# A change to a kernel

A Trainium2 kernel in raw Bass. Each change is traced through the code before it is run; then its result is given, and at the end why.

## The inputs

From the reference program:

~~~python
kernel_name = 'mk_conv_preact_d4_conv_nchw512_r2_067964'
~~~

The reference program's inputs, by name, type and shape:

~~~text
x: float32 [256, 256, 7, 7]
L0_conv_labels: int32 [256]
L0_conv_weight: float32 [42871, 256, 1, 1]
L0_conv_bias: float32 [42871]
L1_conv_w_qkv: float32 [768, 256, 1, 1]
L1_conv_w_dw: float32 [768, 1, 5, 5]
L1_conv_w_pw: float32 [768, 16, 1, 1]
L1_conv_w_proj: float32 [256, 512, 1, 1]
L1_conv_bn_gamma: float32 [256]
L1_conv_bn_beta: float32 [256]
L1_conv_bn_mean: float32 [256]
L1_conv_bn_var: float32 [256]
L2_conv_weight: float32 [1, 32, 1, 1]
L2_conv_bias: float32 [1, 32, 1, 1]
L2_conv_one: float32 [1, 32, 1]
L2_conv_zero: float32 [1, 32, 1]
L2_conv_theta: float32 [1, 2, 1, 1]
L2_conv_scale: float32 [1]
L3_conv_Wq: float32 [32, 256]
L3_conv_Wk: float32 [32, 256]
L3_conv_Wv: float32 [256, 256]
L3_conv_gamma: float32 [1]
~~~

## The kernel

This version passes the check below. Parts that the changes do not touch are left out, as marked.

~~~python
C = 256
HW = 7
S = HW * HW
NB = 16
YB = HW * NB
COLS = S * NB
HALF = COLS // 2
KT = C // 128
GS = 8
D = 16
MT = 6
TAPS = 5
PR = 2 * S
HC = 4
VC = 2 * D + 1
# ... lines 16 to 22 stand in the diff
    eng.sem_inc(met, 1)
def setup_phase(nc, bass, mybir, ins, W, n_classes):
    from contextlib import ExitStack
    f32, i32 = mybir.dt.float32, mybir.dt.int32
    ALU = mybir.AluOpType
    AX = mybir.AxisListType
    ctx = ExitStack()
    with ctx:
        def sb(name, shape, dt=f32):
            return ctx.enter_context(nc.sbuf_tensor(name, shape, dt))
        def ps(name, shape):
            return ctx.enter_context(nc.psum_tensor(name, shape, f32))
        def sem(name):
            return ctx.enter_context(nc.semaphore(name))
# ... lines 37 to 59 left out
        loaded, labels_in = sem("loaded"), sem("labels_in")
        step = sem("step_v")
        ranked, found, turned = sem("ranked"), sem("found"), sem("turned")
        first_ok, place_ok, index_ok = sem("first_ok"), sem("place_ok"), sem("index_ok")
        gathered = sem("gathered")
        bn_rooted, bn_eps = sem("bn_rooted"), sem("bn_eps")
        loads = [
            (W["w_qkv"][:, :, :], ins["w_qkv"]), (W["w_proj"][:, :, :], ins["w_proj"]),
            (W["wv"][:, :, :], ins["wv"]), (W["wqk"][:, :, :], ins["wqk"]),
            (W["mask8"][:, :], ins["c_mask8"]), (W["mask_vo"][:, :], ins["c_mask_vo"]),
# ... lines 70 to 79 left out
        def _(sp):
            sp.dma_start(lab_row_i[:, :], ins["labels"].partition_broadcast(128)).then_inc(labels_in, 16)
            sp.dma_start(lab_col_i[:, :], ins["labels_by_row"]).then_inc(labels_in, 16)
            for dst, src in loads:
                sp.dma_start(dst, src).then_inc(loaded, 16)
            sp.wait_ge(loaded, 16 * len(loads))
        @block.vector
        def _(v):
# ... lines 88 to 99 left out
            link(v.tensor_tensor(same[:, :, :], same[:, :, :], earlier[:, :, :], ALU.mult))
            link(v.tensor_reduce(dups[:, :], same[:, :, :], AX.X, ALU.add))
# ... lines 102 to 104 left out
            for t in range(KT):
                v.tensor_scalar(place[:, t, :], iota[:, :], rank[:, t:t + 1], first[:, t:t + 1],
                                ALU.is_equal, ALU.mult).then_inc(place_ok, 1)
            v.wait_ge(found, 1)
            link(v.tensor_copy(uniq[:, :], p_uniq[:, :]))
            link(v.tensor_scalar(negative[:, :], uniq[:, :], 0.0, float(n_classes), ALU.is_lt, ALU.mult))
            link(v.tensor_tensor(wrapped[:, :], uniq[:, :], negative[:, :], ALU.add))
# ... lines 112 to 114 left out
            link(v.tensor_tensor(W["bn_scale"][:, :], bn_std[:, :], bn[:, 0, :], ALU.mult))
            link(v.tensor_tensor(bn_t[:, :], bn[:, 2, :], W["bn_scale"][:, :], ALU.mult))
            link(v.tensor_tensor(W["bn_shift"][:, :], bn[:, 1, :], bn_t[:, :], ALU.subtract))
# ... lines 118 to 120 left out
        def _(pe):
            pe.wait_ge(first_ok, 1)
            for u in range(KT):
                for t in range(KT):
                    mm = pe.matmul(p_rank[:, u:u + 1], greater[:, t, 128 * u:128 * u + 128],
                                   first[:, t:t + 1], start=(t == 0), stop=(t == KT - 1))
            mm.then_inc(ranked, 1)
            pe.wait_ge(place_ok, KT)
            for u in range(KT):
                for t in range(KT):
                    mm = pe.matmul(p_uniq[:, u:u + 1], place[:, t, 128 * u:128 * u + 128],
                                   lab_col[:, t:t + 1], start=(t == 0), stop=(t == KT - 1))
            mm.then_inc(found, 1)
            pe.wait_ge(gathered, 64)
            for u in range(KT):
                for t in range(KT):
                    mm = pe.transpose(p_w[:, t, 128 * u:128 * u + 128],
                                      rows[:, u, 128 * t:128 * t + 128], W["ident"][:, :])
            mm.then_inc(turned, 1)
        @block.gpsimd
        def _(pool):
            pool.wait_ge(loaded, 16 * len(loads))
            pool.tensor_scalar(bn_t[:, :], bn[:, 3, :], 1e-5, None, ALU.add).then_inc(bn_eps, 1)
# ... lines 144 to 153 left out
def layer_one_phase(nc, bass, mybir, ins, W, dram, chunks):
# ... lines 155 to 158 left out
    AX = mybir.AxisListType
    ctx = ExitStack()
    qt, agg, xpart, x2_out = dram
    with ctx:
        def sb(name, shape):
            return ctx.enter_context(nc.sbuf_tensor(name, shape, f32))
        def ps(name):
            return ctx.enter_context(nc.psum_tensor(name, [128, 512], f32))
        def sem(name):
            return ctx.enter_context(nc.semaphore(name))
        TW = KT * COLS
# ... lines 170 to 175 stand in the diff
        agg_out = sb("agg_out", [128, 2, DB_CH, PR])
        pwbd = sb("pwbd", [128, MT, 128])
        o = sb("o", [128, 2, 2, COLS])
        qr = sb("qr", [128, 4, 2 * PR])
        kT = sb("kT", [PR, 2, 2, 128])
        vT = sb("vT", [PR, 2, 2, 2, HC, VC])
        vk = sb("vk", [128, 2, 2, 2, VO])
# ... lines 183 to 189 stand in the diff
        std = sb("std", [128, KT * NB])
        root = sb("root", [128, KT * NB])
        error = sb("error", [128, KT * NB])
        p_qkv = [ps("p_qkv0"), ps("p_qkv1")]
        p_turn, p_vk, p_out, p_dw = ps("p_turn"), ps("p_vk"), ps("p_out"), ps("p_dw")
        p_g = [ps("p_g0"), ps("p_g1")]
        out_of = p_out[:, :].rearrange("p (r n) -> p r n", r=2)
        turned_of = p_turn[:, :].rearrange("p (r n) -> p r n", r=2)
        def tiles(ap):
            return ap.rearrange("p (t n) -> p t n", n=COLS)
        xa = [tiles(half_a[:, 0:TW]), tiles(half_a[:, TW:2 * TW])]
        z = [tiles(half_a[:, 2 * TW:3 * TW]), tiles(z_odd[:, :])]
        y = tiles(half_a[:, 3 * TW:4 * TW])
        raw = half_b[0:PR, :].rearrange("r (e w n) -> r e w n", e=2, w=8)
        ag = [tiles(half_a[:, 0:MT * COLS]), tiles(half_b[:, 0:MT * COLS])]
        x_in = [sem("x_in0"), sem("x_in1")]
        xb_in = [sem("xb_in0"), sem("xb_in1")]
        xb_st = [sem("xb_st0"), sem("xb_st1")]
        raw_st = [sem("raw_st0"), sem("raw_st1")]
        qd_in = [sem("qd_in0"), sem("qd_in1")]
        tw_in = [sem("tw_in0"), sem("tw_in1")]
# ... lines 211 to 218 stand in the diff
        k_ok, v_ok = sem("k_ok"), sem("v_ok")
        vk_mm, vk_ev, out_mm, den_ok, rden_ok, on_ok = sem("vk_mm"), sem("vk_ev"), sem("out_mm"), sem("den_ok"), sem("rden_ok"), sem("on_ok")
        ot_mm, o_ev, xb_ok = sem("ot_mm"), sem("o_ev"), sem("xb_ok")
        dw_mm, dw_ev = sem("dw_mm"), sem("dw_ev")
        def by_image(ap):
            return ap.rearrange("p t (b s) -> p t b s", b=NB)
        def over_positions(ap):
            return ap.unsqueeze(3).to_broadcast([128, KT, NB, S])
        def wait(eng, s, count):
            if count > 0:
                eng.wait_ge(s, count)
        UN = 8
# ... lines 231 to 237 stand in the diff
            first, last = FILL_RANGE[F // FILLS]
            return first + (F % FILLS) * (last - first + 1) // FILLS
        fills = {}
        for F in range(2 * FILLS):
            fills.setdefault(step_of_fill(F), []).append(F)
# ... lines 243 to 281 stand in the diff
            wait(pe, qr_ok, G)
            wait(pe, o_ev, G - 3)
            for pr in range(2):
                mm = pe.transpose(p_turn[:, PR * pr:PR * pr + PR], raw[:, e, 2 * w2 + pr, 0:128], W["ident"][0:PR, 0:PR])
            mm.then_inc(q_mm, 1)
        def pe_pointwise(pe, G):
            c, e, w2 = (G - GA) // UN, G % UN // 4, G % 4
            if G == GA:
                pe.wait_ge(pw_in, 16)
# ... lines 291 to 300 stand in the diff
                w = 2 * w2 + pr
                for j in range(2):
                    m = 3 * e + 1 + j
# ... lines 304 to 309 stand in the diff
            pe.wait_ge(v_ok, 2 * (G + 1))
            wait(pe, vk_ev, 2 * G)
            for pr in range(2):
                for c in range(HC):
                    mm = pe.matmul(p_vk[32 * c:32 * c + 32, 2 * VC * pr:2 * VC * pr + 2 * VC],
                                   kT[:, G % 2, pr, 32 * c:32 * c + 32], vT[:, G % 2, pr, :, c, :],
                                   start=True, stop=True)
            mm.then_inc(vk_mm, 1)
        def pe_out(pe, G):
            pe.wait_ge(vk_ev, 2 * (G + 1))
            pe.wait_ge(qr_ok, G + 1)
            wait(pe, on_ok, G)
            for pr in range(2):
                for i in range(2):
                    at = PR * pr + S * i
                    mm = pe.matmul(out_of[64 * i:64 * i + S, pr, 0:VO], qr[:, G % 4, at:at + S], vk[:, G % 2, pr, i, :],
                                   start=True, stop=True)
            mm.then_inc(out_mm, 1)
        def pe_out_turn(pe, G):
            pe.wait_ge(on_ok, G + 1)
            wait(pe, o_ev, G)
            pe.wait_ge(qr_ok, min(G + 4, GT))
            for pr in range(2):
                mm = pe.transpose(turned_of[:, pr, 0:128], oN[:, G % 2, pr, :], W["ident"][:, :])
            mm.then_inc(ot_mm, 1)
        def pe_fill(pe, F):
            h, f = F // FILLS, F % FILLS
# ... lines 337 to 343 stand in the diff
            for s in range(3):
                for cp in range(2):
                    ch = DB_CH * 2 * (f // DB_FILLS) + DB_CH * cp + 3 * (f % DB_FILLS) + s
                    mm = pe.matmul(p_dw[NP * cp:NP * cp + NP, PR * s:PR * s + PR], qd[:, QB % 2, :, ch - QB_CH * qb],
                                   tw[:, SB % 2, :, 6 * (F % SB_FILLS) + 2 * s + cp, :], start=True, stop=True)
            mm.then_inc(dw_mm, 1)
        def pe_group(pe, what, n, k):
            i = turn[what, n, k]
# ... lines 352 to 362 stand in the diff
            else:
                m, h = k // 2, k % 2
                pe.wait_ge(o_ev, UN * (n + 1))
                q0 = 0 if n < chunks else 2
                for e in range(2):
                    mm = pe.matmul(bank[:, 0:HALF], W["w_proj"][:, q0 + e, 128 * m:128 * m + 128],
# ... lines 369 to 389 stand in the diff
            fill(0)
            if 0 <= g - 3 < GT:
                pe_out(pe, g - 3)
            pe_slot(pe, g, "b")
            fill(1)
            if 0 <= g - 4 < GT:
# ... lines 396 to 398 left out
        def v_k(v, G):
            e, w2 = G % UN // 4, G % 4
            v.wait_ge(raw_ev, 2 * G + 2)
            wait(v, vk_mm, G - 1)
            v.tensor_scalar(kT[:, G % 2, :, :], raw[:, e, 2 * w2:2 * w2 + 2, 128:256], 0.0, None, ALU.max).then_inc(k_ok, 1)
        def v_vk(v, G):
            v.wait_ge(vk_mm, G + 1)
            wait(v, out_mm, G - 1)
            dst = vk[:, G % 2, :, :, :].rearrange("p r i n -> p (r i) n")
            src = p_vk[:, 0:4 * VC].rearrange("p (k n) -> p k n", k=4)
            v.tensor_tensor(dst[:, :, 0:128].rearrange("p k (c n) -> p k c n", c=HC),
                            src[:, :, 0:2 * D].unsqueeze(2).to_broadcast([128, 4, HC, 2 * D]),
                            W["mask_vo"][:, 0:128].rearrange("p (c n) -> p c n", c=HC).unsqueeze(1).to_broadcast([128, 4, HC, 2 * D]),
                            ALU.mult).then_inc(vk_ev, 1)
            v.tensor_tensor(dst[:, :, 128:VO], src[:, :, 2 * D:VC].to_broadcast([128, 4, 8]),
                            W["mask_vo"][:, 128:VO].unsqueeze(1).to_broadcast([128, 4, 8]),
                            ALU.mult).then_inc(vk_ev, 1)
        def v_norm_out(v, G):
            v.wait_ge(out_mm, G + 1)
            v.tensor_scalar(den[:, :, :], out_of[:, :, 128:VO], 1e-15, None, ALU.add).then_inc(den_ok, 1)
# ... lines 419 to 422 left out
            v.tensor_tensor(oN[:, G % 2, :, :].rearrange("p r (h d) -> p r h d", h=8),
                            out_of[:, :, 0:128].rearrange("p r (h d) -> p r h d", h=8),
                            rden[:, :, :].unsqueeze(3).to_broadcast([128, 2, 8, D]), ALU.mult).then_inc(on_ok, 1)
        def group(key):
            return p_g[turn[key] % 2]
        def v_group(v, what, n, k):
            if what == "sum":
# ... lines 430 to 451 stand in the diff
                                ALU.mult, ALU.add).then_inc(pg_read, 1)
            elif what == "scale":
                at = 2 * n + k
                flat = rstd[:, :, :].rearrange("p t b -> p (t b)")
                v.wait_ge(std_ok, at + 1)
                v.reciprocal(root[:, :], std[:, :]).then_inc(guess_ok, 1)
                v.wait_ge(guess_ok, at + 1)
                v.tensor_tensor(error[:, :], root[:, :], var[:, :], ALU.mult).then_inc(error_ok, 1)
                v.wait_ge(error_ok, 2 * at + 1)
                v.scalar_tensor_tensor(error[:, :], error[:, :], -0.5, root[:, :], ALU.mult, ALU.mult).then_inc(error_ok, 1)
# ... lines 462 to 472 stand in the diff
                cols = xa[n % 2][:, m, HALF * h:HALF * h + HALF]
                v.scalar_tensor_tensor(cols, group(("l0", n, k))[:, 0:HALF], W["b_sub"][:, m:m + 1], cols,
                                       ALU.add, ALU.add).then_inc(pg_read, 1)
            else:
                m, h = k // 2, k % 2
                v.wait_ge(pg_mm, turn["proj", n, k] + 1)
                if k == 0:
                    if n < chunks:
                        v.wait_ge(xb_ok, 2 * (n + 1))
                    else:
                        v.wait_ge(xb_in[n % 2], 16 * ((n - chunks) // 2 + 1))
                cols = xb[:, n % 2, m, HALF * h:HALF * h + HALF]
# ... lines 485 to 494 stand in the diff
            v_slot(v, g, "a")
            if 0 <= g - 2 < GT:
                v_vk(v, g - 2)
            v_slot(v, g, "b")
# ... lines 499 to 514 stand in the diff
                a.activation(vT[:, G % 2, :, i, :, 0:2 * D], src.rearrange("r q (c n) -> r q c n", c=HC), ACT.Copy,
                             scale=W["image_of"][:, i:i + 1]).then_inc(v_ok, 1)
        def a_kv_of_agg(a, G):
            a.wait_ge(pw_mm, G - GA + 1)
            src = p_qkv[G % 2][0:PR, :].rearrange("r (q n) -> r q n", q=2)
            wait(a, vk_mm, G - 1)
            a.activation(kT[:, G % 2, :, :], src[:, :, 0:128], ACT.Relu)
            a_v(a, G, src[:, :, 128:256])
        def a_q(a, G):
            a.wait_ge(q_mm, G + 1)
            wait(a, out_mm, G - 3)
            a.activation(qr[:, G % 4, :], p_turn[:, 0:2 * PR], ACT.Relu).then_inc(qr_ok, 1)
        def a_fill(a, F):
            DB = F // DB_FILLS
            a.wait_ge(dw_mm, F + 1)
            if F % DB_FILLS == 0:
                wait(a, agg_st[DB % 2], 32 * (DB // 2))
            at = 3 * (F % DB_FILLS)
            a.activation(agg_out[:, DB % 2, at:at + 3, :].rearrange("p s n -> p (s n)"), p_dw[:, 0:3 * PR],
                         ACT.Copy).then_inc(dw_ev, 1)
        def a_out(a, G):
            P, e, w2 = G // UN, G % UN // 4, G % 4
            a.wait_ge(ot_mm, G + 1)
            if G % UN == 0 and P >= 2:
                a.wait_ge(pg_mm, turn["proj", P - 2, 3] + 1)
            a.activation(o[:, P % 2, e, 2 * PR * w2:2 * PR * w2 + 2 * PR].rearrange("p (r i s) -> p r i s", r=2, i=2),
# ... lines 541 to 553 stand in the diff
            wait(a, guess_ok, at)
            a.activation(std[:, :], var[:, :], ACT.Sqrt).then_inc(std_ok, 1)
        def a_residual(a, P):
            a.wait_ge(pg_read, turn["l0", P, 3] + 1)
            wait(a, xb_st[P % 2], 16 * (P // 2))
            for m in range(KT):
                a.activation(xb[:, P % 2, m, :], xa[P % 2][:, m, :], ACT.Identity,
                             bias=W["bn_shift"][:, m:m + 1]).then_inc(xb_ok, 1)
        def a_step(a, g):
            c, u = g // UN, g % UN
            def fill(slot):
                F = fill_in(g, slot)
# ... lines 566 to 577 stand in the diff
                a.wait_ge(raw_ev, 2 * G + 2)
# ... lines 579 to 584 stand in the diff
                a_out(a, g - 4)
# ... lines 586 to 592 stand in the diff
            sp.dma_start(xa[n % 2], ins["x"][n]).then_inc(x_in[n % 2], 16)
        def sp_store_raw(sp, c, e):
            sp.wait_ge(raw_ev, 16 * c + 8 * e + 8)
            h, w0 = c // (chunks // 2), UN * (c % (chunks // 2))
            sp.dma_start(qt[h][:, w0:w0 + UN, QKV * e:QKV * e + QKV], raw[:, e, :, :]).then_inc(raw_st[e], 16)
        def sp_load_part(sp, P):
            sp.wait_ge(xb_st[P % 2], 16 * (P // 2))
            sp.dma_start(xb[:, P % 2, :, :], xpart[P - chunks]).then_inc(xb_in[P % 2], 16)
        def sp_store_part(sp, P):
# ... lines 602 to 615 stand in the diff
            for i in range(2):
                for p0, p1 in ((0, S - 1), (S - 1, S)):
                    sp.dma_start(tw[S * i + p0:S * i + p1, SB % 2, i, :, :],
                                 ins["w_toep"][p0:p1, SB_CH * sb_:SB_CH * sb_ + SB_CH, :]).then_inc(tw_in[SB % 2], 16)
        def sp_store_agg(sp, DB):
            per = FILLS // DB_FILLS
            h, db = DB // per, DB % per
            sp.wait_ge(dw_ev, DB_FILLS * (DB + 1))
            for cp in range(2):
# ... lines 625 to 636 stand in the diff
                sp.wait_ge(qr_ok, GA)
                sp.wait_ge(k_ok, GA)
# ... lines 639 to 673 stand in the diff
        block = ctx.enter_context(nc.Block())
        @block.sync
        def _(sp):
            for n in range(2):
                sp.dma_start(xa[n], ins["x"][n]).then_inc(x_in[n], 16)
            sp.dma_start(pwbd[:, :, :], ins["w_pw"]).then_inc(pw_in, 16)
# ... lines 680 to 682 left out
            for g in range(FIRST, LAST + 1):
                sp_step(sp, g)
            for b in range(2):
                sp.wait_ge(xb_st[b], 16 * chunks)
        @block.tensor
        def _(pe):
            pe.wait_ge(ones_ok, 5)
            for g in range(FIRST, LAST + 1):
                pe_step(pe, g)
        @block.vector
        def _(v):
# ... lines 694 to 699 left out
            for g in range(FIRST, LAST + 1):
                v_step(v, g)
        @block.scalar
        def _(a):
            for g in range(FIRST, LAST + 1):
# ... lines 705 to 708 left out
def gate_and_attention_phase(nc, bass, mybir, W, x2, out, ins, chunks):
# ... lines 710 to 713 left out
    AX = mybir.AxisListType
    ctx = ExitStack()
    G = C // GS
    GR = 2 * G
    BH = NB // 2
    with ctx:
        def sb(name, shape):
            return ctx.enter_context(nc.sbuf_tensor(name, shape, f32))
        def ps(name, shape):
            return ctx.enter_context(nc.psum_tensor(name, shape, f32))
        def sem(name):
            return ctx.enter_context(nc.semaphore(name))
        x2_in = sb("x2", [128, KT, COLS])
        x2_gate = sb("x2_gate", [128, KT, COLS])
        x3 = [sb("x3_0", [128, KT, COLS]), sb("x3_1", [128, KT, COLS]), sb("x3_2", [128, KT, COLS])]
        def normed(it, k):
            return x2_in if k == 0 else x3[it % 3]
        def scaled(it, k):
            return z2 if k == 0 else z3[it % 2]
        x4 = sb("x4", [128, KT, COLS])
        zc = [sb("zc2", [128, KT, COLS]), sb("zc3", [128, KT, COLS])]
        z2 = sb("z2", [128, KT, COLS])
        z3 = [sb("z3_0", [128, KT, COLS]), sb("z3_1", [128, KT, COLS])]
        sq = [sb("sq2", [128, KT, COLS]), sb("sq3", [128, KT, COLS])]
        stat = [sb("stat2", [128, KT * NB]), sb("stat3", [128, KT * NB])]
        mean = [sb("mean2", [128, KT, NB]), sb("mean3", [128, KT, NB])]
        var = [sb("var2", [128, KT * NB]), sb("var3", [128, KT * NB])]
        rstd = [sb("rstd2", [128, KT, NB]), sb("rstd3", [128, KT, NB])]
        prod = sb("prod", [128, KT, COLS])
        gapped = sb("gapped", [128, KT, COLS])
# ... lines 744 to 770 left out
        qv = sb("qv", [128, KT, NB])
        gapc = sb("gapc", [128, KT * NB])
        gapm = sb("gapm", [128, KT, NB])
# ... lines 774 to 777 left out
        f_sb = sb("f_sb", [G + 2, COLS])
        g_sb = sb("g_sb", [G + 2, COLS])
# ... lines 780 to 797 left out
        sems = {name: sem("p2_" + name) for name in names}
        def done(ins_, name):
            return ins_.then_inc(sems[name], 1)
        def wait(eng, name, count):
            if not isinstance(count, int) or count > 0:
                eng.wait_ge(sems[name], count)
        def by_image(ap):
            return ap.rearrange("p t (b s) -> p t b s", b=NB)
        def over_positions(ap):
            return ap.unsqueeze(3).to_broadcast([128, KT, NB, S])
# ... lines 808 to 820 left out
        def v_sum(v, it, k):
# ... lines 822 to 826 left out
            done(v.tensor_reduce(stat[k][:, :], by_image(normed(it, k)[:, :, :]), AX.X, ALU.add), f"sum{k + 2}")
        def v_mean(v, it, k):
            wait(v, f"g_mm{k + 2}", 2 * it + 1)
            wait(v, f"centred{k + 2}", it)
            done(v.tensor_scalar(mean[k][:, :, :].rearrange("p t b -> p (t b)"), p_wide[:, k, 0:KT * NB],
                                 1.0 / (GS * S), None, ALU.mult), f"mean{k + 2}")
        def v_centre(v, it, k):
            wait(v, f"mean{k + 2}", it + 1)
            wait(v, f"z{k + 2}", it)
            done(v.tensor_tensor(by_image(zc[k][:, :, :]), by_image(normed(it, k)[:, :, :]),
                                 over_positions(mean[k][:, :, :]), ALU.subtract), f"centred{k + 2}")
            if k == 0:
                wait(v, "gapm", it)
                done(v.scalar_tensor_tensor(gapc[:, :], stat[0][:, :], 1.0 / S,
                                            mean[0][:, :, :].rearrange("p t b -> p (t b)"),
                                            ALU.mult, ALU.subtract), "gapc")
        def v_square_sum(v, it, k):
            wait(v, f"squared{k + 2}", it + 1)
            if k == 0:
                wait(v, "gapc", it + 1)
            done(v.tensor_reduce(stat[k][:, :], by_image(sq[k][:, :, :]), AX.X, ALU.add), f"sum{k + 2}")
        def v_var(v, it, k):
            wait(v, f"g_mm{k + 2}", 2 * it + 2)
            done(v.tensor_scalar(var[k][:, :], p_wide[:, k, 0:KT * NB], 1.0 / (GS * S), 1e-5,
                                 ALU.mult, ALU.add), f"var{k + 2}")
        def v_scale(v, it, k):
# ... lines 853 to 857 left out
            done(v.tensor_tensor(by_image(scaled(it, k)[:, :, :]), by_image(zc[k][:, :, :]),
                                 over_positions(rstd[k][:, :, :]), ALU.mult), f"z{k + 2}")
# ... lines 860 to 862 left out
        def v_gap(v, it):
# ... lines 864 to 866 left out
            done(v.tensor_tensor(gapm[:, :, :].rearrange("p t b -> p (t b)"), gapc[:, :],
                                 rstd[0][:, :, :].rearrange("p t b -> p (t b)"), ALU.mult), "gapm")
        def v_hot(v, it):
            wait(v, "s_ev", it + 1)
            v_then(v, it, v.tensor_reduce(best[:, :], g_image(s_sb[:, :]), AX.X, ALU.max), "best")
# ... lines 872 to 874 left out
            v_then(v, it, v.tensor_tensor(hot[:, :], hot[:, :], countdown[:, :], ALU.mult), "counted")
            v_then(v, it, v.tensor_reduce(last[:, :], g_image(hot[:, :]), AX.X, ALU.max), "last")
            done(v.tensor_tensor(g_image(hot_exact[:, :]), g_image(hot[:, :]), g_over(last[:, :]),
                                 ALU.is_equal), "hot")
        def v_dist(v, it):
            v_then(v, it, v.tensor_scalar(idx[:, :], last[:, :], -1.0, float(S), ALU.mult, ALU.add), "idx")
            for r in range(1, HW):
                if r == 1:
                    i = v.tensor_scalar(row[:, :], idx[:, :], float(HW * r), None, ALU.is_ge)
                else:
                    i = v.scalar_tensor_tensor(row[:, :], idx[:, :], float(HW * r), row[:, :], ALU.is_ge, ALU.add)
                done(i, "row")
                wait(v, "row", (HW - 1) * it + r)
            v_then(v, it, v.scalar_tensor_tensor(col[:, :], row[:, :], -float(HW), idx[:, :],
                                                 ALU.mult, ALU.add), "col")
            for k, at in enumerate((row, col)):
                done(v.tensor_tensor(dist[:, k, :].rearrange("g (b y) -> g b y", b=BH),
                                     ruler[:, :].rearrange("g (b y) -> g b y", b=BH),
                                     at[:, :].unsqueeze(2).to_broadcast([GR, BH, HW]), ALU.subtract), "apart")
            wait(v, "apart", 2 * it + 2)
            for k in range(2):
                done(v.tensor_scalar(dist[:, k, :], dist[:, k, :], W["theta"][:, k:k + 1], None, ALU.mult), "dist")
        def v_picked(v, it):
            for t in range(KT):
                wait(v, "hot_mm", 2 * it + t + 1)
                done(v.tensor_tensor(by_half(prod[:, t, :]), by_half(z2[:, t, :]), rows_by_half(t),
                                     ALU.mult), "picked")
            wait(v, "picked", 2 * it + 2)
            v_then(v, it, v.tensor_reduce(qv[:, :, :], by_image(prod[:, :, :]), AX.X, ALU.add), "qv")
            done(v.tensor_tensor(by_image(prod[:, :, :]), by_image(z2[:, :, :]),
                                 over_positions(qv[:, :, :]), ALU.mult), "prod")
# ... lines 906 to 995 left out
        def pe_stat(pe, it, k, n):
            wait(pe, f"sum{k + 2}", 2 * it + n + 1)
            if n == 1:
                wait(pe, f"mean{k + 2}", it + 1)
            else:
                wait(pe, f"var{k + 2}", it)
# ... lines 1002 to 1007 left out
        def pe_group_sum(pe, src, name):
            for t in range(KT):
                for i in range(2):
                    mm = pe.matmul(p_group[G * i:G * i + G, 0, 0:HALF], sel[:, t, :], by_half(src[:, t, :])[:, i],
                                   start=(t == 0), stop=(t == KT - 1))
            done(mm, name)
        def pe_spread(pe, sel_rows, src, t, name):
            for i in range(2):
                mm = pe.matmul(p_rows[t][:, i, 0:HALF], sel_rows[G * i:G * i + G, t, :],
# ... lines 1017 to 1041 left out
        def pe_fg(pe, it):
            wait(pe, "z3", it + 1)
            wait(pe, "x4_ok", 2 * it - 1)
            for t in range(KT):
                for h in range(2):
                    mm = pe.matmul(p_a[2 * G * h:2 * G * h + 2 * G, 0, 0:HALF], W["wqk"][:, t, :],
                                   z3[it % 2][:, t, HALF * h:HALF * h + HALF], start=(t == 0), stop=(t == KT - 1))
            done(mm, "fg_mm")
        def pe_scores(pe, it):
            wait(pe, "fg_ev", 4 * it + 4)
            for h in range(2):
                for q in range(4):
                    f, g = (two_images(t[:, :], 4 * h + q) for t in (f_sb, g_sb))
                    mm = pe.matmul(p_a[0:PR, h, PR * q:PR * q + PR], g, f, start=True, stop=True)
                done(mm, "score_mm")
        def pe_hh(pe, it, n):
# ... lines 1058 to 1062 left out
            for q in range(2):
                for t in range(KT):
                    mm = pe.matmul(p_b[0:PR, n % 2, C * q:C * q + C], two_images(z3[it % 2][:, t, :], 2 * n + q),
                                   W["wv"][:, t, :], start=(t == 0), stop=(t == KT - 1))
                done(mm, "hh_mm")
        def pe_turn(pe, it):
            wait(pe, "probs", it + 1)
            for h in range(2):
                wait(pe, "hh_ev", 4 * it + 3 + h)
                for q in range(4):
                    mm = pe.transpose(p_b[0:PR, h, PR * q:PR * q + PR], sc[:, h, q, :], W["ident"][0:PR, 0:PR])
                done(mm, "bt_mm")
        def pe_out(pe, it, m):
            for h in range(2):
# ... lines 1077 to 1079 left out
                for q in range(4):
                    mm = pe.matmul((p_a, p_b)[m][:, h, PR * q:PR * q + PR],
# ... lines 1082 to 1112 left out
        def a_square(a, it, k):
            wait(a, f"centred{k + 2}", it + 1)
            done(a.activation(sq[k][:, :, :], zc[k][:, :, :], ACT.Square), f"squared{k + 2}")
# ... lines 1116 to 1118 left out
        def a_gap(a, it):
            wait(a, "gap_mm", it + 1)
            done(a.activation(gap_sim[:, :], p_group[0:GR, 0, 0:HALF], ACT.Copy,
                              scale=W["g_par"][:, 2:3]), "gap_ev")
# ... lines 1123 to 1176 left out
        def g_root(g, it, k):
            wait(g, f"var{k + 2}", it + 1)
# ... lines 1179 to 1226 left out
        def _(sp):
            for dst, src in loads:
                sp.dma_start(dst, src).then_inc(sems["consts"], 16)
            bodies(sp, sp_body)
            sp.wait_ge(sems["stored"], 16 * chunks)
# ... lines 1232 to 1256 left out
def program(nc, ins, out, chunks, n_classes):
# ... lines 1258 to 1262 left out
    xpart = nc.dram_tensor("x1_scratch", (chunks, 128, KT, COLS), f32, kind="Internal").ap()
    qt = nc.dram_tensor("qkv_scratch", (2, PR, NP, 3 * C), f32, kind="Internal").ap()
    agg = nc.dram_tensor("agg_scratch", (2, NP, 3 * C, PR), f32, kind="Internal").ap()
    ctx = ExitStack()
    with ctx:
        W = {}
# ... lines 1269 to 1274 left out
        ):
            W[name] = ctx.enter_context(nc.sbuf_tensor(name, shape, f32))
# ... lines 1277 to 1301 left out
def kernel(x, L0_conv_labels, L0_conv_weight, L0_conv_bias, L1_conv_w_qkv, L1_conv_w_dw, L1_conv_w_pw,
# ... lines 1303 to 1311 left out
    chunks = x.shape[0] // NB
# ... lines 1313 to 1320 left out
    w_qkv = heads(wq).reshape(3 * C, KT, 128).transpose(2, 1, 0)
    w_pw = heads(np.asarray(L1_conv_w_pw).reshape(3 * C, D)).reshape(MT, 8, D, D)
    pwbd = np.zeros((8, D, MT, 8, D), np.float32)
# ... lines 1324 to 1327 left out
    f, slot, cp = np.ogrid[0:C // 2, 0:3, 0:2]
# ... lines 1329 to 1359 left out
~~~

## The check

Each version is built for the chip and then run in the instruction-level simulator with its race detector on. The run must end, and the outputs must be finite and agree with the reference within bounds. A version can fail by a data race, a semaphore race, a deadlock, NaN or inf, wrong values, a read of memory that it has not written, or a refusal by the build. The simulator fills memory that was never written with NaN and refuses most reads of bytes that still belong to an earlier tile.

## Change 1, to the kernel above

~~~diff
--- before.py
+++ after.py
@@ -16,7 +16,8 @@
 VO = 128 + 8
 QKV = 3 * 128
 NP = 64
-QB_FILLS, SB_FILLS, DB_FILLS = 16, 4, 8
+QB_FILLS, SB_FILLS, DB_FILLS = 16, 4, 4
+QD_PARTS = 4
 QB_CH, SB_CH, DB_CH = 6 * QB_FILLS, 6 * SB_FILLS, 3 * DB_FILLS
 BIG = 1e30
 def settle(eng, met):
@@ -170,6 +171,7 @@
         half_a = sb("half_a", [128, 4 * TW])
         half_b = sb("half_b", [128, 2 * 8 * QKV])
         z_odd = sb("z_odd", [128, TW])
+        sq = sb("sq", [128, KT, COLS])
         xb = sb("xb", [128, 2, KT, COLS])
         qd = sb("qd", [PR, 2, NP, QB_CH])
         tw = sb("tw", [PR, 2, 2, SB_CH, S])
@@ -183,7 +185,7 @@
         rden = sb("rden", [128, 2, 8])
         den = sb("den", [128, 2, 8])
         oN = sb("oN", [128, 2, 2, 128])
-        stat = sb("stat", [128, KT * NB])
+        stat = sb("stat", [128, 2, KT * NB])
         mean = sb("mean", [128, KT, NB])
         var = sb("var", [128, KT * NB])
         rstd = sb("rstd", [128, KT, NB])
@@ -211,8 +213,9 @@
         agg_st = [sem("agg_st0"), sem("agg_st1")]
         ag_in = [sem("ag_in0"), sem("ag_in1")]
         pw_in, ones_ok, blank_ok = sem("pw_in"), sem("ones_ok"), sem("blank_ok")
-        summed, mean_ok, centred, squared = sem("summed"), sem("mean_ok"), sem("centred"), sem("squared")
-        rstd_ok, scaled = sem("rstd_ok"), sem("scaled")
+        summed = [sem("summed0"), sem("summed1")]
+        centred, squared = [sem("centred0"), sem("centred1")], [sem("squared0"), sem("squared1")]
+        rstd_ok, scaled = sem("rstd_ok"), [sem("scaled0"), sem("scaled1")]
         std_ok, guess_ok, error_ok = sem("std_ok"), sem("guess_ok"), sem("error_ok")
         pg_mm, pg_read = sem("pg_mm"), sem("pg_read")
         qkv_mm, raw_ev, q_mm, qr_ok, pw_mm = sem("qkv_mm"), sem("raw_ev"), sem("q_mm"), sem("qr_ok"), sem("pw_mm")
@@ -231,7 +234,7 @@
         GA = UN * chunks
         GT = 2 * GA
         NP2 = 2 * chunks
-        FIRST, LAST = -UN - 1, GT + UN
+        FIRST, LAST = -UN - 3, GT + UN + 1
         FILLS = 3 * C // 6
         FILL_RANGE = ((GA // 2 + 4, GA - 6), (GA + 5, GA + 48))
         def step_of_fill(F):
@@ -243,39 +246,36 @@
         def fill_in(g, slot):
             mine = fills.get(g, [])
             return mine[slot] if slot < len(mine) else None
-        PE_AT = {(1, "b"): [("stat", 1)], (2, "c"): [("l0", 0)], (3, "a"): [("l0", 1)], (3, "b"): [("l0", 2)],
-                 (3, "c"): [("l0", 3)], (4, "b"): [("stat", 2)], (5, "a"): [("proj", 0)], (5, "c"): [("proj", 1)],
-                 (6, "a"): [("stat", 3)], (6, "b"): [("proj", 2)], (7, "a"): [("proj", 3)], (7, "c"): [("stat", 0)]}
-        V_AT = {(0, "a"): [("centre", 0)], (1, "a"): [("square_sum", 0)], (1, "c"): [("var", 0)], (2, "b"): [("scale", 0)],
-                (3, "a"): [("l0", 0)], (3, "b"): [("l0", 1)], (3, "c"): [("l0", 2)], (4, "a"): [("l0", 3), ("sum", 1)],
-                (4, "c"): [("centre", 1)], (5, "b"): [("proj", 0)], (5, "c"): [("square_sum", 1)],
-                (6, "a"): [("proj", 1)], (6, "b"): [("var", 1)], (6, "c"): [("proj", 2)],
-                (7, "a"): [("scale", 1)], (7, "b"): [("proj", 3), ("sum", 0)]}
-        def chunk_for(g, what, k):
-            c, u = g // UN, g % UN
-            if what == "proj":
-                return c - 1 if 0 <= c - 1 < NP2 else None
-            ahead = (what, k) in (("sum", 0), ("stat", 0))
-            n = c + 2 if ahead else c + 1
-            return n if 0 <= n < chunks else None
+        PE_AT = {(0, "a"): [("stat", 1, 1)], (1, "c"): [("l0", 0, 1)], (2, "a"): [("l0", 1, 1)], (2, "b"): [("l0", 2, 1)],
+                 (3, "a"): [("l0", 3, 1)], (4, "b"): [("stat", 2, 1)], (4, "c"): [("proj", 0, -1)],
+                 (6, "a"): [("stat", 3, 1), ("stat", 0, 2)], (6, "b"): [("proj", 1, -1)], (6, "c"): [("proj", 2, -1)],
+                 (7, "b"): [("proj", 3, -1)]}
+        V_AT = {(0, "a"): [("proj", 3, -2)], (0, "b"): [("var", 0, 1)], (1, "a"): [("scale", 0, 1)],
+                (2, "a"): [("l0", 0, 1)], (2, "b"): [("l0", 1, 1)], (3, "a"): [("l0", 2, 1)],
+                (3, "c"): [("l0", 3, 1), ("sum", 1, 1)], (4, "c"): [("centre", 1, 1)],
+                (5, "b"): [("proj", 0, -1), ("sum", 0, 2)], (5, "c"): [("square_sum", 1, 1)],
+                (6, "b"): [("var", 1, 1), ("centre", 0, 2)], (6, "c"): [("proj", 1, -1)],
+                (7, "a"): [("scale", 1, 1)], (7, "b"): [("proj", 2, -1)], (7, "c"): [("square_sum", 0, 2)]}
+        def due(table, g, slot):
+            for what, k, ahead in table.get((g % UN, slot), ()):
+                n = g // UN + ahead
+                if 0 <= n < (NP2 if what == "proj" else chunks):
+                    yield what, n, k
         turn = {}
         for g in range(FIRST, LAST + 1):
             for slot in "abc":
-                for what, k in PE_AT.get((g % UN, slot), ()):
-                    n = chunk_for(g, what, k)
-                    if n is not None:
-                        turn[what, n, k] = len(turn)
-        def pe_qkv(pe, g):
+                for key in due(PE_AT, g, slot):
+                    turn[key] = len(turn)
+        def pe_qkv(pe, g, r):
             c, e, w2 = g // UN, g % UN // 4, g % 4
-            if g % UN == 0:
-                pe.wait_ge(scaled, 2 * c + 2)
-            for r in range(2):
-                n, w = 2 * g + r, 2 * w2 + r
-                wait(pe, raw_ev, n - 1)
-                for t in range(KT):
-                    mm = pe.matmul(p_qkv[r][0:PR, 0:QKV], z[c % 2][:, t, PR * w:PR * w + PR],
-                                   W["w_qkv"][:, t, QKV * e:QKV * e + QKV], start=(t == 0), stop=(t == KT - 1))
-                mm.then_inc(qkv_mm, 1)
+            n, w = 2 * g + r, 2 * w2 + r
+            if n % (2 * UN) == 0:
+                pe.wait_ge(scaled[1], c + 1)
+            wait(pe, raw_ev, n - 1)
+            for t in range(KT):
+                mm = pe.matmul(p_qkv[r][0:PR, 0:QKV], z[c % 2][:, t, PR * w:PR * w + PR],
+                               W["w_qkv"][:, t, QKV * e:QKV * e + QKV], start=(t == 0), stop=(t == KT - 1))
+            mm.then_inc(qkv_mm, 1)
         def pe_q_turn(pe, G):
             e, w2 = G % UN // 4, G % 4
             pe.wait_ge(raw_ev, 2 * G + 2)
@@ -291,10 +291,6 @@
                 pe.wait_ge(raw_ev, 2 * GA)
             if G % UN == 0:
                 pe.wait_ge(ag_in[c % 2], 16 * MT * (c // 2 + 1))
-            pe.wait_ge(qr_ok, G)
-            pe.wait_ge(o_ev, G - 3)
-            pe.matmul(p_turn[:, 0:2 * PR], pwbd[:, 3 * e, :], ag[c % 2][:, 3 * e, 2 * PR * w2:2 * PR * w2 + 2 * PR],
-                      start=True, stop=True).then_inc(q_mm, 1)
             if G >= GA + 2:
                 pe.wait_ge(v_ok, 2 * (G - 1))
             for pr in range(2):
@@ -304,6 +300,10 @@
                     mm = pe.matmul(p_qkv[G % 2][0:PR, 256 * pr + 128 * j:256 * pr + 128 * j + 128],
                                    ag[c % 2][:, m, PR * w:PR * w + PR], pwbd[:, m, :], start=True, stop=True)
             mm.then_inc(pw_mm, 1)
+            pe.wait_ge(qr_ok, G)
+            pe.wait_ge(o_ev, G - 3)
+            pe.matmul(p_turn[:, 0:2 * PR], pwbd[:, 3 * e, :], ag[c % 2][:, 3 * e, 2 * PR * w2:2 * PR * w2 + 2 * PR],
+                      start=True, stop=True).then_inc(q_mm, 1)
         def pe_vk(pe, G):
             if G < GA:
                 pe.wait_ge(k_ok, G + 1)
@@ -337,7 +337,7 @@
             qb = f // QB_FILLS
             QB, SB = F // QB_FILLS, F // SB_FILLS
             if F % QB_FILLS == 0:
-                pe.wait_ge(qd_in[QB % 2], 16 * (QB // 2 + 1))
+                pe.wait_ge(qd_in[QB % 2], 16 * QD_PARTS * (QB // 2 + 1))
             if F % SB_FILLS == 0:
                 pe.wait_ge(tw_in[SB % 2], 64 * (SB // 2 + 1))
             wait(pe, dw_ev, F)
@@ -352,11 +352,11 @@
             bank = p_g[i % 2]
             wait(pe, pg_read, i - 1)
             if what == "stat":
-                pe.wait_ge(summed, 4 * n + k + 1)
-                mm = pe.matmul(bank[:, 0:KT * NB], W["mask8"][:, :], stat[:, :], start=True, stop=True)
+                pe.wait_ge(summed[k // 2], 2 * n + k % 2 + 1)
+                mm = pe.matmul(bank[:, 0:KT * NB], W["mask8"][:, :], stat[:, k // 2, :], start=True, stop=True)
             elif what == "l0":
                 m, h = k // 2, k % 2
-                pe.wait_ge(scaled, 2 * n + 1)
+                pe.wait_ge(scaled[0], n + 1)
                 for t in range(KT):
                     mm = pe.matmul(bank[:, 0:HALF], W["w_sub"][:, t, 128 * m:128 * m + 128],
                                    y[:, t, HALF * h:HALF * h + HALF], start=(t == 0), stop=(t == KT - 1))
@@ -369,21 +369,21 @@
                                    o[:, n % 2, e, HALF * h:HALF * h + HALF], start=(e == 0), stop=(e == 1))
             mm.then_inc(pg_mm, 1)
         def pe_slot(pe, g, slot):
-            for what, k in PE_AT.get((g % UN, slot), ()):
-                n = chunk_for(g, what, k)
-                if n is not None:
-                    pe_group(pe, what, n, k)
+            for what, n, k in due(PE_AT, g, slot):
+                pe_group(pe, what, n, k)
         def pe_step(pe, g):
             def fill(slot):
                 F = fill_in(g, slot)
                 if F is not None:
                     pe_fill(pe, F)
+            if 0 <= g < GA:
+                pe_qkv(pe, g, 0)
             if 0 <= g - 1 < GA:
                 pe_q_turn(pe, g - 1)
             elif GA <= g - 1 < GT:
                 pe_pointwise(pe, g - 1)
             if 0 <= g < GA:
-                pe_qkv(pe, g)
+                pe_qkv(pe, g, 1)
             pe_slot(pe, g, "a")
             if 0 <= g - 2 < GT:
                 pe_vk(pe, g - 2)
@@ -430,22 +430,30 @@
                 if k == 0:
                     v.wait_ge(x_in[n % 2], 16 * (n // 2 + 1))
                     if n > 0:
-                        v.wait_ge(pg_mm, turn["stat", n - 1, 3] + 1)
+                        v.wait_ge(pg_mm, turn["stat", n - 1, 1] + 1)
                 else:
                     v.wait_ge(pg_read, turn["l0", n, 3] + 1)
-                v.tensor_reduce(stat[:, :], by_image(xa[n % 2]), AX.X, ALU.add).then_inc(summed, 1)
+                    if n > 0:
+                        v.wait_ge(pg_mm, turn["stat", n - 1, 3] + 1)
+                v.tensor_reduce(stat[:, k, :], by_image(xa[n % 2]), AX.X, ALU.add).then_inc(summed[k], 1)
             elif what == "centre":
                 v.wait_ge(pg_mm, turn["stat", n, 2 * k] + 1)
                 v.tensor_scalar(mean[:, :, :].rearrange("p t b -> p (t b)"), group(("stat", n, 2 * k))[:, 0:KT * NB],
                                 1.0 / (GS * S), None, ALU.mult).then_inc(pg_read, 1)
                 v.wait_ge(pg_read, turn["stat", n, 2 * k] + 1)
-                dst = y if k == 0 else z[n % 2]
+                if k == 0:
+                    dst = y
+                    if n > 0:
+                        v.wait_ge(pg_mm, turn["l0", n - 1, 3] + 1)
+                else:
+                    dst = z[n % 2]
+                    wait(v, qkv_mm, 16 * (n - 1))
                 v.tensor_tensor(by_image(dst), by_image(xa[n % 2]), over_positions(mean[:, :, :]),
-                                ALU.subtract).then_inc(centred, 1)
+                                ALU.subtract).then_inc(centred[k], 1)
             elif what == "square_sum":
-                v.wait_ge(squared, 2 * n + k + 1)
-                src = z[n % 2] if k == 0 else y
-                v.tensor_reduce(stat[:, :], by_image(src), AX.X, ALU.add).then_inc(summed, 1)
+                v.wait_ge(squared[k], n + 1)
+                v.wait_ge(pg_mm, turn["stat", n, 2 * k] + 1)
+                v.tensor_reduce(stat[:, k, :], by_image(sq[:, :, :]), AX.X, ALU.add).then_inc(summed[k], 1)
             elif what == "var":
                 v.wait_ge(pg_mm, turn["stat", n, 2 * k + 1] + 1)
                 v.tensor_scalar(var[:, :], group(("stat", n, 2 * k + 1))[:, 0:KT * NB], 1.0 / (GS * S), 1e-5,
@@ -462,11 +470,10 @@
                 v.wait_ge(error_ok, 2 * at + 2)
                 v.scalar_tensor_tensor(flat, error[:, :], 1.5, root[:, :], ALU.add, ALU.mult).then_inc(rstd_ok, 1)
                 v.wait_ge(rstd_ok, at + 1)
-                if k == 1:
-                    v.wait_ge(squared, 2 * n + 2)
+                v.wait_ge(squared[k], n + 1)
                 dst = y if k == 0 else z[n % 2]
                 v.tensor_tensor(by_image(dst), by_image(dst), over_positions(rstd[:, :, :]),
-                                ALU.mult).then_inc(scaled, 1)
+                                ALU.mult).then_inc(scaled[k], 1)
             elif what == "l0":
                 m, h = k // 2, k % 2
                 v.wait_ge(pg_mm, turn["l0", n, k] + 1)
@@ -485,10 +492,8 @@
                 v.scalar_tensor_tensor(cols, group(("proj", n, k))[:, 0:HALF], W["bn_scale"][:, m:m + 1], cols,
                                        ALU.mult, ALU.add).then_inc(pg_read, 1)
         def v_slot(v, g, slot):
-            for what, k in V_AT.get((g % UN, slot), ()):
-                n = chunk_for(g, what, k)
-                if n is not None:
-                    v_group(v, what, n, k)
+            for what, n, k in due(V_AT, g, slot):
+                v_group(v, what, n, k)
         def v_step(v, g):
             if 0 <= g - 1 < GA:
                 v_k(v, g - 1)
@@ -499,16 +504,14 @@
             if 0 <= g - 3 < GT:
                 v_norm_out(v, g - 3)
             v_slot(v, g, "c")
-        def a_raw(a, g):
-            e, w2 = g % UN // 4, g % 4
-            for r in range(2):
-                n, w = 2 * g + r, 2 * w2 + r
-                a.wait_ge(qkv_mm, n + 1)
-                if w == 0:
-                    wait(a, raw_st[e], 16 * (g // UN))
-                    wait(a, k_ok, g - 4)
-                    wait(a, q_mm, g - 4)
-                a.activation(raw[:, e, w, :], p_qkv[r][0:PR, 0:QKV], ACT.Copy).then_inc(raw_ev, 1)
+        def a_raw(a, g, r):
+            e, w = g % UN // 4, 2 * (g % 4) + r
+            a.wait_ge(qkv_mm, 2 * g + r + 1)
+            if w == 0:
+                wait(a, raw_st[e], 16 * (g // UN))
+                wait(a, k_ok, g - 4)
+                wait(a, q_mm, g - 4)
+            a.activation(raw[:, e, w, :], p_qkv[r][0:PR, 0:QKV], ACT.Copy).then_inc(raw_ev, 1)
         def a_v(a, G, src):
             wait(a, vk_mm, G - 1)
             for i in range(2):
@@ -541,13 +544,12 @@
                          turned_of[:, :, 0:128].rearrange("p r (i s) -> p r i s", i=2)[:, :, :, 0:S],
                          ACT.Copy).then_inc(o_ev, 1)
         def a_square(a, n, k):
-            a.wait_ge(centred, 2 * n + k + 1)
-            if k == 0:
-                wait(a, qkv_mm, 16 * (n - 1))
-                a.activation(z[n % 2], y, ACT.Square).then_inc(squared, 1)
-            else:
-                a.wait_ge(pg_mm, turn["l0", n, 3] + 1)
-                a.activation(y, z[n % 2], ACT.Square).then_inc(squared, 1)
+            a.wait_ge(centred[k], n + 1)
+            if k == 1:
+                a.wait_ge(summed[0], 2 * n + 2)
+            elif n > 0:
+                a.wait_ge(summed[1], 2 * n)
+            a.activation(sq[:, :, :], y if k == 0 else z[n % 2], ACT.Square).then_inc(squared[k], 1)
         def a_root(a, n, k):
             at = 2 * n + k
             a.wait_ge(pg_read, turn["stat", n, 2 * k + 1] + 1)
@@ -566,12 +568,12 @@
                 if F is not None:
                     a_fill(a, F)
             G = g - 1
-            if 0 <= G < GT:
+            if 0 <= g < GA:
+                a_raw(a, g, 0)
+            if 0 <= G < GA:
                 a_q(a, G)
             if 0 <= g < GA:
-                a_raw(a, g)
-            if u == 0 and 0 <= c + 1 < chunks:
-                a_square(a, c + 1, 0)
+                a_raw(a, g, 1)
             if u == 5 and 0 <= c + 1 < chunks:
                 a_square(a, c + 1, 1)
             if 0 <= G < GA:
@@ -579,6 +581,7 @@
                 a_v(a, G, raw[:, G % UN // 4, 2 * (G % 4):2 * (G % 4) + 2, 256:384])
             elif GA <= G < GT:
                 a_kv_of_agg(a, G)
+                a_q(a, G)
             fill(0)
             fill(1)
             if 0 <= g - 4 < GT:
@@ -586,7 +589,9 @@
             fill(2)
             if u == 2 and 0 <= c < chunks:
                 a_residual(a, c)
-            if u in (1, 6) and 0 <= c + 1 < chunks:
+            if u == 6 and 0 <= c + 2 < chunks:
+                a_square(a, c + 2, 0)
+            if u in (0, 6) and 0 <= c + 1 < chunks:
                 a_root(a, c + 1, u // 6)
         def sp_load_x(sp, n):
             wait(sp, xb_ok, 2 * (n - 1))
@@ -602,14 +607,16 @@
             sp.wait_ge(pg_read, turn["proj", P, 3] + 1)
             dst = xpart[P] if P < chunks else x2_out[P - chunks]
             sp.dma_start(dst, xb[:, P % 2, :, :]).then_inc(xb_st[P % 2], 16)
-        def sp_load_qd(sp, QB):
+        def sp_load_qd(sp, QB, part):
             per = FILLS // QB_FILLS
             h, qb = QB // per, QB % per
-            if qb == 0:
+            if qb == 0 and part == 0:
                 for e in range(2):
                     sp.wait_ge(raw_st[e], 16 * (chunks // 2) * (h + 1))
-            wait(sp, dw_mm, QB_FILLS * (QB - 1))
-            sp.dma_start(qd[:, QB % 2, :, :], qt[h][:, :, QB_CH * qb:QB_CH * qb + QB_CH]).then_inc(qd_in[QB % 2], 16)
+            if part == 0:
+                wait(sp, dw_mm, QB_FILLS * (QB - 1))
+            w0, w1 = NP // QD_PARTS * part, NP // QD_PARTS * (part + 1)
+            sp.dma_start(qd[:, QB % 2, w0:w1, :], qt[h][:, w0:w1, QB_CH * qb:QB_CH * qb + QB_CH]).then_inc(qd_in[QB % 2], 16)
         def sp_load_tw(sp, SB):
             sb_ = SB % (FILLS // SB_FILLS)
             wait(sp, dw_mm, SB_FILLS * (SB - 1))
@@ -625,12 +632,14 @@
                 at = DB_CH * (2 * db + cp)
                 sp.dma_start(agg[h][:, at:at + DB_CH, :],
                              agg_out[NP * cp:NP * cp + NP, DB % 2, :, :]).then_inc(agg_st[DB % 2], 16)
-        def sp_load_agg(sp, c):
+        def sp_load_agg(sp, c, m):
             h, w0 = c // (chunks // 2), UN * (c % (chunks // 2))
-            if w0 == 0:
+            if w0 == 0 and m == 0:
                 for b in range(2):
                     sp.wait_ge(agg_st[b], 32 * (FILLS // DB_FILLS // 2) * (h + 1))
-            if c == 0:
+            if m > 0:
+                pass
+            elif c == 0:
                 sp.wait_ge(raw_ev, 2 * (GA - UN) + 2)
                 sp.wait_ge(xb_ok, 2 * chunks)
             elif c == 1:
@@ -639,35 +648,36 @@
                 for e in range(2):
                     sp.wait_ge(raw_st[e], 16 * chunks)
             else:
-                sp.wait_ge(pw_mm, UN * (c - 1))
-            for m in range(MT):
-                sp.dma_start(ag[c % 2][:, m, :].rearrange("p (w n) -> p w n", w=UN),
-                             agg[h][w0:w0 + UN, 128 * m:128 * m + 128, :].rearrange("w p n -> p w n")
-                             ).then_inc(ag_in[c % 2], 16)
+                sp.wait_ge(q_mm, GA + UN * (c - 1))
+            sp.dma_start(ag[c % 2][:, m, :].rearrange("p (w n) -> p w n", w=UN),
+                         agg[h][w0:w0 + UN, 128 * m:128 * m + 128, :].rearrange("w p n -> p w n")
+                         ).then_inc(ag_in[c % 2], 16)
         def sp_step(sp, g):
             c, u = g // UN, g % UN
             if g % 4 == 0 and 4 <= g <= GA:
                 sp_store_raw(sp, (g - 4) // UN, (g - 4) // 4 % 2)
-            if u == 0 and 0 <= c - 2 < NP2:
+            if u == 1 and 0 <= c - 2 < NP2:
                 sp_store_part(sp, c - 2)
             if u == 2 and chunks <= c < NP2:
                 sp_load_part(sp, c)
             if u == 3 and 0 <= c and c + 2 < chunks:
                 sp_load_x(sp, c + 2)
             if g == GA - 3:
-                sp_load_agg(sp, 0)
-            if u == 1 and 1 <= c - chunks + 1 < chunks:
-                sp_load_agg(sp, c - chunks + 1)
+                for m in range(MT):
+                    sp_load_agg(sp, 0, m)
+            if 1 <= u <= MT and 1 <= c - chunks + 1 < chunks:
+                sp_load_agg(sp, c - chunks + 1, u - 1)
             for F in fills.get(g, ()):
                 if F % SB_FILLS == 0 and F // SB_FILLS + 1 < 2 * FILLS // SB_FILLS and F > 0:
                     sp_load_tw(sp, F // SB_FILLS + 1)
                 QB = F // QB_FILLS + 1
-                if F % QB_FILLS == 0 and F > 0 and QB < 2 * FILLS // QB_FILLS and QB % (FILLS // QB_FILLS) > 1:
-                    sp_load_qd(sp, QB)
+                if F % (QB_FILLS // QD_PARTS) == 0 and QB % (FILLS // QB_FILLS) > 1:
+                    sp_load_qd(sp, QB, F % QB_FILLS * QD_PARTS // QB_FILLS)
             for h in range(2):
                 if g == (h + 1) * GA // 2 + 1:
                     for QB in range(2):
-                        sp_load_qd(sp, h * FILLS // QB_FILLS + QB)
+                        for part in range(QD_PARTS):
+                            sp_load_qd(sp, h * FILLS // QB_FILLS + QB, part)
             for F in fills.get(g - 1, ()):
                 if F % DB_FILLS == DB_FILLS - 1:
                     sp_store_agg(sp, F // DB_FILLS)
~~~

### Trace

1. Hunks in order.
 - Constants: DB_FILLS 8→4, so DB_CH 24→12; QD_PARTS=4.
 - Buffers: new `sq`; `stat` gets two rows.
 - Semaphores: `summed`, `centred`, `squared`, `scaled` become pairs; `mean_ok` goes.
 - FIRST/LAST widen by 2 and 1.
 - PE_AT/V_AT/`due` replace `chunk_for`. `pe_qkv` is split by r. `pe_pointwise` does kv before q.
 - `pe_fill` waits 16·QD_PARTS per batch. The stat, l0, centre, square_sum and scale waits are rewritten.
 - `a_raw` is split, `a_square` writes `sq`, and the ACT order in a step changes.
 - SP: qd loads in quarters, agg loads one m per step, x2 stores at u=1.

2. Sizes. `sq` adds 2·784·4=6272 B and `stat` adds 128 B. `agg_out` loses 2·12·98·4=9408 B. The net falls, so space closes. Three more semaphores than before. NP=64 windows per half, 8 per chunk, puts chunks at 16: GA=128, GT=256, FILLS=128, FIRST=-11, LAST=265.

3. Does the pipeline start in time? g=-11 is c=-2, u=5: V `("sum",0,2)` gives n=0. At g=-10 come PE stat 0, V centre 0 and `a_square(a, c + 2, 0)`. At g=-9: square_sum 0. At g=-8: stat 1, var 0, `a_root(0,0)`. At g=-7: scale 0. Every chunk-0 key exists. At the end, V proj 3 of P=31 has c=33, u=0, g=264, and its store is at g=265=LAST. Closed.

4. `pg_read` counts V's reads, so V must read in PE's turn order. PE per cycle: stat1, l0 0,1,2,3, stat2, proj0, stat3, stat0(n+1), proj1, proj2, proj3. V: proj3 of the previous cycle, var0, l0 0..3, centre1, proj0, var1, centre0, proj1, proj2. The orders are identical, and both sides use the same `due` range, so the edges drop the same keys. Banks alternate by turn, and PE's `wait(pe, pg_read, i - 1)` covers the read two turns back. No bank conflict.

5. Can those waits cycle? PE (6,b) proj1 needs the stat3 read, V (6,b), which needs stat3 from PE (6,a). That needs square_sum 1 from V (5,c), which needs ACT u=5, which needs centre 1 from V (4,c). PE (6,c) needs the stat0 read, also V (6,b). PE (7,b) needs V (6,c). PE (0,a) stat1 needs V (7,c), which needs `squared[0]` from ACT u=6, which needs V (6,b). l0 2 at PE (2,b) needs the l0 0 read at V (2,a). proj0 at (4,c) needs o_ev 8(P+1); G=8P+7 is turned at g=8P+11, one step earlier. All point backwards.

6. `sq` is shared by both normalisations. Square(n,1) waits `summed[0]` ≥ 2n+2, so square_sum(n,0) has finished. The later sum(0,n+1) only raises the count. Square(n,0) waits `summed[1]` ≥ 2n, so square_sum(n-1,1) has finished. For n=0 nothing read earlier. V reads after `squared[k]` ≥ n+1. Closed.

7. `stat` rows. Sum(0,n) waits for stat(n-1,1), sum(1,n) for stat(n-1,3), and square_sum for stat(n,2k). Each is PE's last read of that row. PE's wait on `summed[k // 2]` ≥ 2n+k%2+1 fits two increments per n.

8. `y`: centre 0 waits for `l0` (n-1,3), PE's last reader. `a_square(…,1)` no longer writes `y`. Scale waits `squared[k]` before overwriting what ACT reads. `z[n%2]`: centre 1 waits qkv_mm 16(n-1), which is all of chunk n-2. `mean`: between two centres V waits for a `squared` that follows the earlier `centred`. `var`: var0(n+1) at (0,b) follows scale 1, whose `std_ok` and `error_ok` waits end both readers. Is `xa` reloaded too soon? Load of n=c+2 waits xb_ok 2(c+1); ACT's residual comes after its wait on `centred[1]` for that chunk, so V's centre read is included.

9. `pe_qkv` split: r=0 of chunk c waits `scaled[1]` ≥ c+1 at n%16==0. Bank 0 waits raw_ev 2g-1 and bank 1 raw_ev 2g. ACT does a_raw(g,0), a_q(g-1), a_raw(g,1); PE does qkv 0, q_turn(g-1), qkv 1. The orders match. Overwriting raw at w=0 still needs k_ok and q_mm g-4 and the store.

10. Pointwise: PE issues kv then q, and ACT a_kv then a_q, so no inversion. The kv banks wait `v_ok` 2(G-1) or raw_ev 2·GA. `p_turn` keeps qr_ok G and o_ev G-3; out_turn(g-4) still waits qr_ok g. `load_agg` for c≥2 waits q_mm GA+8(c-1); q is now the last read of `ag` per G, so it covers chunk c-2. Trip c=2: q_mm 136 comes at PE step 136, and SP asks at step 137.

11. `ag` pieces: chunk 1 loads at g=129..134 and is used at 137, with ag_in 16·6·1. Chunk 15 loads at c=30, u=1..6. Only m=0 waits, and later m on the same queue follow it. ag[0] covers xa0, xa1, z0; raw_ev 242 and xb_ok 32 free them, and `y` lies beyond. ag[1] covers half_b to 4704. a_v(GA-1) reads raw from 3072+6·384=5376, outside it; a_v(GA-2) lies before a_q(GA-1) on ACT's FIFO (the Trainium skill says strict FIFO).

12. qd quarters: F=16,20,24,28 give QB=2, parts 0,1,2,3. Part 0 waits dw_mm 16. PE at F=32 waits qd_in[0] ≥ 128 = 64 from QB 0 plus four of 16. F=0 gives QB=1 and F=128 gives QB=9, both excluded and loaded by the prologue; F=240 gives QB=16, excluded. At QB=8 the wait is 320 = 5·64. Correct.

13. `agg_out` halves. At three fills a step, could ACT F=8 wait for DB 0's store while SP is held first? SP's earlier wait in that step is dw_mm 8 for tw, which needs PE F=7, hence dw_ev 7, which is ACT F=6 in DB 1. None needs DB 0's store. In general F=4k's load needs ACT up to 4k-2, hence store k-3, issued at least a step earlier. No cycle. `load_agg` waits 32·16·(h+1) per parity; 32 DBs per half, two DMAs each, match. Half 0's last fill is at step 122, its store at 123, the load at 125.

14. Channels: ch spans 24·(f//4)+12cp+3(f%4)+s. Sixteen fills span 96=QB_CH, so the qd index stays in range. The taps' order must follow the same map. The host lines after `f, slot, cp = np.ogrid[...]` are left out, so it is not shown whether they use DB_FILLS and DB_CH. Nothing printed contradicts it.

15. xb: the store of P at u=1 of c=P+2 waits V (0,a). Residual and part load at u=2 wait `xb_st`. a_out(8P) waits proj(P-2,3), which PE issues at c=P-1, u=7, before step 8P+4. Closed.

16. Weighing: no fault is found. The riskiest new access is the shared `sq`, closed by `a.wait_ge(summed[0], 2 * n + 2)` and `a.wait_ge(summed[1], 2 * n)`. The residual doubt is the unseen host tap order. The forecast is that the version passes.

Verdict before the run: it passes the check (chance of passing: 88 in 100).

### Result

The version passed the check. It also gave the right result on a Trainium2 chip.

## Why change 1 passed

A near version failed with a data race:

~~~text
RaceCondition: Single-core race (core 0)
WRITE(half_a) without proper synchronization with prior op READ(half_a) which is PE instruction #5504, but this WRITE is only synchronized with PE instructions through #5503. The current op is SDMA packets on HWDGE queue of SP (qSPDynamicHW) engines 0,1,2,3,4,5,6,7,8,9,10,11,12,13,14,15 (#594 on engine 0).
Prior Instruction I-9732 :  PE Matmult wait:S[o_ev]>=180 out=[dt.float32@p_turn_set:[[512, 128], [1, 196]]] in=[dt.float32@half_a_set+2940:[[6272, 128], [1, 196]], dt.float32@pwbd_set+384:[[768, 128], [1, 128]]] start_tensor_calc=True stop_tensor_calc=True tile_size=(128, 128) tile_position=(0, 0)  update:S[q_mm]++1
[cut]
~~~

From that version to this one:

~~~diff
--- before.py
+++ after.py
@@ -649,5 +649,5 @@
                     sp.wait_ge(raw_st[e], 16 * chunks)
             else:
-                sp.wait_ge(pw_mm, UN * (c - 1))
+                sp.wait_ge(q_mm, GA + UN * (c - 1))
             sp.dma_start(ag[c % 2][:, m, :].rearrange("p (w n) -> p w n", w=UN),
                          agg[h][w0:w0 + UN, 128 * m:128 * m + 128, :].rearrange("w p n -> p w n")
~~~

The easiest place to break was the `ag` reload. `pe_pointwise` now runs the k/v matmuls first, with `mm.then_inc(pw_mm, 1)`. The query matmul follows: it reads `ag[c % 2][:, 3 * e, ...]` and increments `q_mm`. So `pw_mm` no longer covers the last read. `sp.wait_ge(q_mm, GA + UN * (c - 1))` does.

The near version kept `sp.wait_ge(pw_mm, UN * (c - 1))`. Its message names a PE matmul with `S[o_ev]>=180`, so G=183, chunk 6. There e=1 and w2=3, and 3·784 + 2·98·3 = 2940, the printed `half_a_set+2940`. G=183 gives the 56th `pw_mm`, and chunk 8 waits for 8·7 = 56. The load into the same buffer could therefore start while that query read was open. The message says this: ordered through PE #5503, not #5504. The new wait is 128+56 = 184, which is exactly the increment on that matmul.

Before the change, the query matmul stood ahead of the k/v matmuls. The Trainium skill's TensorE page says matmuls start and complete in program order, so `pw_mm` covered it.

The deciding rule comes from the code and the message: the reload must wait on an increment that covers the last matmul that reads the buffer.

The trace in hindsight. The forecast was right. Step 10 decided it: q is the last read of `ag` per G, and the wait reaches q_mm 136 for chunk 2, at PE step 136 against SP step 137. Step 16 ranks `sq` as riskiest, while the near run broke at `ag`, which step 10 had already closed. Step 14 left the tap order open because host lines are left out; the correct result in the simulator and on the chip settles it.

To carry over. When matmuls that share an input buffer are reordered within a step, check that the reload of that buffer waits on a semaphore that covers the matmul that now reads it last, with the count recomputed for that semaphore's own start.
